# A change to a kernel

A Trainium2 kernel in raw Bass. Each change is traced through the code before it is run; then its result is given, and at the end why.

## The inputs

From the reference program:

~~~python
kernel_name = 'mk_pixart_resid_d1_seqx_r4_2f8f26'
~~~

The reference program's inputs, by name, type and shape:

~~~text
x: float32 [2, 1024, 256]
ctx_1024: float32 [2, 154, 256]
condB_tau: float32 [2]
fside_BxS2_0: float32 [2, 154]
L0_xcond_Wq: float32 [256, 256]
L0_xcond_bq: float32 [256]
L0_xcond_Wk: float32 [256, 256]
L0_xcond_bk: float32 [256]
L0_xcond_Wv: float32 [256, 256]
L0_xcond_bv: float32 [256]
L0_xcond_Wo: float32 [256, 256]
L0_xcond_bo: float32 [256]
L0_ffn_router_w: float32 [256, 8]
L0_ffn_router_b: float32 [8]
L0_ffn_w1: float32 [8, 256, 2048]
L0_ffn_b1: float32 [8, 2048]
L0_ffn_w2: float32 [8, 1024, 256]
L0_ffn_b2: float32 [8, 256]
~~~

## The kernel

This version passes the check below. Parts that the changes do not touch are left out, as marked.

~~~python
from contextlib import ExitStack
import numpy as np
import concourse.bass as bass
from concourse import mybir
ALU = mybir.AluOpType
ACT = mybir.ActivationFunctionType
AX_X = mybir.AxisListType.X
F32 = mybir.dt.float32
BF16 = mybir.dt.bfloat16
I32 = mybir.dt.int32
U32 = mybir.dt.uint32
P = 128
BATCH, SEQ, DIM = 2, 1024, 256
# ... lines 14 to 18 left out
EXPERTS, HIDDEN = 8, 1024
# ... lines 20 to 22 left out
TILES = TOKENS // P
# ... lines 24 to 26 left out
TPC = CHUNK // P
KD = DIM // P
GROUPS = HEADS // 4
PIECE = 32
PIECES = P // PIECE
WHOLE_TILES = 13
MIXED_TILES = 5
SLOT_TILES = WHOLE_TILES + MIXED_TILES
MIXED_AT = (3, 6, 9, 12, 15)
WHOLE_SLOTS = P * WHOLE_TILES
MIXED_PIECES = MIXED_TILES * PIECES
QUARTERS = 4
HQ = HIDDEN // QUARTERS
KH = HQ // P
# ... lines 41 to 47 left out
HEADS_PER_BANK = BANK // CTX
# ... lines 49 to 52 left out
EXPERT_W = KD * 2 * HQ + KH * DIM
# ... lines 54 to 60 left out
Q_AT = {1: (-1, 2), 2: (-1, 11), 3: (0, 9)}
TURN_X, PROJECT_0, PROJECT_1, LESS_HIGH_0, LESS_HIGH_1, LESS_MID_0, LESS_MID_1 = 0, 2, 4, 5, 6, 8, 9
HALF = HEADS // KD
PAIRS = len(Q_PARTS)
PROBS = 6
# ... lines 66 to 74 stand in the diff
ARGMAX_AT = {0: (CHUNKS_LAST, 2), 1: (CHUNKS_LAST, 6)}
RANK_AT = {0: (CHUNKS_LAST, 3), 1: (CHUNKS_LAST, 7)}
PLACE_AT = {0: (CHUNKS_LAST, 4), 1: (CHUNKS_LAST, 8)}
def constants():
    p = np.arange(P)
    parts = {
# ... lines 81 to 87 left out
        "slot_start": np.tile(P * np.arange(WHOLE_TILES), (P, 1)),
        "piece_start": np.tile(PIECE * np.arange(MIXED_PIECES), (P, 1)),
        "piece_back": np.tile((PIECE * (np.arange(MIXED_PIECES)[None, :] - np.arange(PIECES)[:, None])).reshape(1, -1), (P, 1)),
        "piece_lane": np.tile(PIECE * np.arange(PIECES), (P, 1)),
        "mixed_slot": P * np.arange(MIXED_TILES)[None, :] + p[:, None],
# ... lines 93 to 99 left out
    at, spans = 0, {}
# ... lines 101 to 106 left out
def build(nc, x, ctx_t, tau, delta, wq, bq, wk, bk, wv, bv, wo, bo, rw, rb, weights, b1, b2, const, ones, minus_ones, out,
# ... lines 108 to 110 left out
    with ctx:
        def sb(name, shape, dt=F32, stack=ctx):
            return stack.enter_context(nc.sbuf_tensor(name, shape, dt))
        def bank(name):
            return ctx.enter_context(nc.psum_tensor(name, [P, BANK], F32))
        def sem(name):
            return ctx.enter_context(nc.semaphore(name))
        consts = sb("consts", [P, CONSTANTS.shape[1]])
        slot_row = sb("slot_row", [P, 2, SLOT_TILES], U32)
        bias_row = sb("bias_row", [P, QUARTERS, MIXED_TILES], U32)
        tile_expert = sb("tile_expert", [1, WHOLE_TILES + MIXED_PIECES], I32)
# ... lines 122 to 127 left out
        b1_sb = sb("b1_sb", [P, QUARTERS * EXPERTS, HIDDEN_BLOCKS])
        b1_of = sb("b1_of", [P, WHOLE_TILES, QUARTERS, HIDDEN_BLOCKS])
        sb("first_experts", [P, EARLY_EXPERTS * EXPERT_W], stack=early)
# ... lines 131 to 190 left out
        before = sb("before", [P, CHUNKS, EXPERTS], BF16, early)
        chunk_count = sb("chunk_count", [P, EXPERTS], stack=early)
        place = sb("place", [P, TPC, EXPERTS], stack=early)
# ... lines 194 to 216 left out
        room_to_slot = sb("room_to_slot", [P, WHOLE_TILES], stack=early)
        lane_used = sb("lane_used", [P, PIECES], stack=early)
        lane_to_piece = sb("lane_to_piece", [P, PIECES, MIXED_PIECES], stack=early)
        unused = sb("unused", [P, SLOT_TILES], stack=early)
        spare = sb("spare", [P, 2, SLOT_TILES], stack=early)
        whole_ended = sb("whole_ended", [1, WHOLE_TILES, EXPERTS], stack=early)
        piece_ended = sb("piece_ended", [1, MIXED_PIECES, EXPERTS], stack=early)
        expert_f = sb("expert_f", [1, WHOLE_TILES + MIXED_PIECES], stack=early)
        mixed_ended = sb("mixed_ended", [P, MIXED_TILES, EXPERTS], stack=early)
        mixed_expert = sb("mixed_expert", [P, MIXED_TILES], stack=early)
# ... lines 227 to 240 stand in the diff
        piece_w1 = sb("piece_w1", [P, PIECES, KD * 2 * HQ])
        piece_w2 = sb("piece_w2", [P, PIECES, KH * DIM])
        b1_rows = nc.dram_tensor("b1_rows", (QUARTERS * EXPERTS, 2 * HQ), F32).ap()
        banks = [bank(f"bank{n}") for n in range(8)]
        score_ps, st_ps, o_ps, work_ps = banks[0:2], banks[2:4], banks[4:6], banks[6:8]
        h_ps, y_ps, xin_ps = banks[0:3], banks[3:6], banks[6:8]
# ... lines 247 to 257 left out
        s_b2 = sem("s_b2")
        b1_stored = sem("b1_stored")
        b1_turned = sem("b1_turned")
        b1_copied = sem("b1_copied")
        s_quarter = [sem(f"s_quarter{q}") for q in range(QUARTERS)]
# ... lines 263 to 271 left out
        gathered = [sem(f"gathered{n}") for n in range(GATHERS)]
# ... lines 273 to 338 left out
        rooms_done = sem("rooms_done")
        info_ready = sem("info_ready")
        routed = sem("routed")
        tables_done = sem("tables_done")
# ... lines 343 to 349 stand in the diff
        u_ready = sem("u_ready")
        w1_moved = sem("w1_moved")
        y_ready = sem("y_ready")
        y_added = sem("y_added")
        mixed_ready = sem("mixed_ready")
        w1_copied = sem("w1_copied")
# ... lines 356 to 364 stand in the diff
            return (c + 2) % 3
        def route_due(c, i, table):
            return [chunk for chunk, at in table.items() if (c, i) == at]
        def out_ps(t):
            n = t % TPC if t >= TILES - TPC else 0
            return (work_ps, score_ps, st_ps, o_ps)[n]
        def mixed(n):
            return n % SLOT_TILES in MIXED_AT
        def mixed_count(n):
            q, j = divmod(n, SLOT_TILES)
            return MIXED_TILES * q + sum(at <= j for at in MIXED_AT)
        def whole_count(n):
            return n + 1 - mixed_count(n)
        def tile_at(n):
            j = n % SLOT_TILES
            return WHOLE_TILES + MIXED_AT.index(j) if mixed(j) else whole_count(j) - 1
        def last_mixed(n):
            return max((i for i in range(n) if mixed(i)), default=None)
        def mixed_at(m):
            return m // MIXED_TILES * SLOT_TILES + MIXED_AT[m % MIXED_TILES]
        def whole_at(w):
            return [i for i in range(QUARTERS * SLOT_TILES) if not mixed(i)][w]
        def next_mixed(n):
            i = next((i for i in range(n + 1, QUARTERS * SLOT_TILES) if mixed(i)), None)
            back = -1 if last_mixed(n + 1) is None else last_mixed(n + 1)
            return (None, 0, 0) if mixed(n) or i is None else (i, n - back - 1, i - back - 1)
        def downs(n):
            first = [last_mixed(n)] if mixed(n) and last_mixed(n) is not None else []
            return first, [n - 2] if n >= 2 and not mixed(n - 2) else []
        steps_all = QUARTERS * SLOT_TILES
        down_order = sum((sum(downs(n), []) for n in range(steps_all)), [])
# ... lines 396 to 418 stand in the diff
            else:
                engine.wait_ge(u_ready, whole_count(n))
        STEPS = SCORE_BANKS * TPC
        SCHEDULE = [(c, i) for c in range(-1, CHUNKS) for i in range(STEPS)] + [(CHUNKS, 0), (CHUNKS, 1)]
        def due(c, i, step):
            chunk, n = divmod(STEPS * (c - 1) + i - step, STEPS)
# ... lines 425 to 427 left out
        def unit_due(c, i, lag):
            chunk, unit = divmod(STEPS * c + i - UNIT_AT - lag, STEPS)
# ... lines 430 to 434 left out
        def q_ps(c):
            return o_ps if c == 2 else work_ps
        def max_due(c, i):
            return [(c - at[0], m) for m, at in enumerate(MAX_AT) if i == at[1] and 0 <= c - at[0] < CHUNKS]
        def stack_at(h):
            return KD * (h % HALF) + h // HALF
        def score_step(i):
            bank_of, t = divmod(i, TPC)
            m, n = divmod(bank_of, HALF_BANKS)
            first = HEADS_PER_BANK * n
            return t, m, first, min(HEADS_PER_BANK, HALF - first)
# ... lines 446 to 448 left out
        def _(sp):
# ... lines 450 to 462 left out
            def load_first_q(m):
                for n, part in enumerate(Q_PARTS):
                    if part == 0:
                        continue
                    if n == Q_PARTS.index(1):
                        sp.wait_ge(first_mid, m + 1)
                    if n == Q_PARTS.index(2):
                        sp.wait_ge(first_low, m + 1)
                    sp.dma_start(q_rows(0, n)[:, m::KD, :], q_split[:, 0, m, part, :]).then_inc(first_q_loaded[m], 16)
            def load_q(c):
                if c >= 3:
                    sp.wait_ge(st_ready, UNITS * (c - 2))
                for n, part in enumerate(Q_PARTS):
                    if n == 0:
                        sp.wait_ge(q_high, KD * (c + 1))
                    if n == Q_PARTS.index(1):
                        sp.wait_ge(q_mid, KD * c)
                    if n == Q_PARTS.index(2):
                        sp.wait_ge(q_low, KD * c)
                    sp.dma_start(q_rows(c, n), q_split[:, c % 2, :, part, :]).then_inc(q_loaded[c], 16)
            def load_k(b):
                sp.wait_ge(k_split_done, b + 1)
                for n, part in enumerate(K_PARTS):
# ... lines 486 to 492 left out
            def load_experts(q, first, last):
                for e in range(first, last):
                    sp.dma_start(w_sb[:, (q % 2) * EXPERTS + e, :], weights[q, :, e, :]).then_inc(s_quarter[q], 16)
# ... lines 496 to 538 left out
            sp.dma_start(b2_sb[:, :, :].rearrange("p e n -> p (e n)"),
                         b2.rearrange("(o n) -> o n", o=1).to_broadcast([P, EXPERTS * DIM])).then_inc(s_b2, 16)
            sp.wait_ge(b1_copied, 1)
            sp.dma_start(b1_rows.rearrange("e (m n) -> (e m) n", n=P), b1_t[:, :]).then_inc(b1_stored, 16)
            for e in range(EXPERTS):
# ... lines 544 to 550 stand in the diff
            pool.memset(row_buf[:, 0, :], 0.0).then_inc(pool_ready, 1)
            pool.memset(minus_half[:, :], -0.5).then_inc(pool_ready, 1)
            pool.memset(k_stack[0:STACK, :, :, CTX:CTX_PAD], 0.0).then_inc(pool_ready, 1)
            pool.memset(v_main[:, :, :, :], 0.0).then_inc(pool_ready, 1)
            pool.memset(v_rest[:, :, :, :, :], 0.0).then_inc(pool_ready, 1)
            def power(var, rstd, mv, t0, n, signal):
                pool.tensor_scalar(var[:, t0:t0 + n], mv[:, t0:t0 + n, 1], EPS, None, ALU.add).then_inc(pool_step, 1)
                count[0] += 1
                pool.wait_ge(pool_step, count[0])
                pool.tensor_tensor(rstd[:, t0:t0 + n], var[:, t0:t0 + n], minus_half[:, 0:n],
                                   ALU.pow).then_inc(signal, 1)
            count = [0]
# ... lines 563 to 567 left out
            def add_bo(c):
# ... lines 569 to 572 left out
                pool.tensor_tensor(at, at, bo_sb[:, :].rearrange("p (o n) -> p o n", o=1).to_broadcast([P, TPC, DIM]),
                                   ALU.add).then_inc(x_biased, 1)
# ... lines 575 to 594 left out
            for b in range(BATCH):
                pool.wait_ge(v_copied, b + 1)
                pool.tensor_tensor(v_main[:, b, :, 0:HDIM], v_tmp[:, b, 0, :].rearrange("p (h d) -> p h d", d=HDIM),
                                   bv_sb[:, :].rearrange("p (h d) -> p h d", d=HDIM), ALU.add).then_inc(v_done, 1)
                pool.tensor_tensor(v_tmp[:, b, 1, :], v_tmp[:, b, 1, :], bv_sb[:, :], ALU.add).then_inc(v_biased, 1)
# ... lines 600 to 641 left out
                                   const_of("token_number")[:, t:t + 1], ALU.is_equal, ALU.mult).then_inc(last_hots, 1)
            pool.wait_ge(routed, 1)
            pool.wait_ge(zeros_stored, 16)
            for n in range(TPC):
                pool.wait_ge(rows_stored[n], 16 * CHUNKS)
# ... lines 647 to 712 stand in the diff
                        left.remove(i - last_quarter)
            for j in left:
                store_out(j)
            pool.wait_ge(s_out, 16 * SLOT_TILES)
        @block.tensor
        def _(pe):
            def keep_busy(n, ps):
                for _ in range(n):
                    pe.matmul(ps[:, :], warm[:, 0:P], warm[:, :], start=True, stop=True)
            pe.wait_ge(warm_ready, 1)
            keep_busy(WARM_UPS, st_ps[0])
# ... lines 724 to 752 left out
            def scores(c, i):
# ... lines 754 to 771 left out
                t, m, first, heads = score_step(i)
                if c == 0 and i >= BUSY_FROM:
                    keep_busy(1, score_bank(c, i))
                for n in range(heads):
                    at = KD * (first + n) + m
# ... lines 777 to 816 left out
            def values_rest(c, g):
# ... lines 818 to 823 left out
                pe.matmul(o_ps[group % 2][:, :], v_rest[:, c // 2, g, :, :].rearrange("p j n -> p (j n)"),
                          probs[:, UNITS_PER_GROUP * group % PROBS, :], start=True, stop=False,
                          skip_group_check=True).then_inc(pv_done, 1)
            def values(c, g):
# ... lines 828 to 830 left out
                for j in range(4):
                    pe.matmul(o_ps[group % 2][32 * j:32 * j + 32, :], v_main[:, c // 2, 4 * g + j, :],
                              probs[:, (n + j) % PROBS, :], start=False, stop=True,
                              skip_group_check=True).then_inc(pv_done, 1)
            def rank(c, ps):
# ... lines 836 to 853 left out
                for t in range(TPC - 1):
                    pe.matmul(ranks[:, EXPERTS * (t + 1):].rearrange("p (t e) -> p t e", e=EXPERTS), ones_b[:, :],
                              all_tiles(onehot_b[:, TPC * c + t, :], TPC - 1 - t), start=False, stop=False)
                pe.matmul(ranks.rearrange("p (t e) -> p t e", e=EXPERTS), ones_b[:, :], all_tiles(before[:, c, :], TPC),
# ... lines 858 to 863 stand in the diff
                        pe.wait_ge(last_hots, t - (TILES - TPC) + 1)
                    ins = pe.matmul(ps[:, 0:P], room_hot[:, t, :], token_at[:, t, :], start=(t == first), stop=(t == last - 1))
                ins.then_inc(signal, 1)
            def turn_o(t):
# ... lines 868 to 871 left out
                elif t > 0 and c < CHUNKS - 1:
# ... lines 873 to 882 left out
            def turn_on(t):
# ... lines 884 to 886 left out
                elif t % TPC >= 2 and t < TILES - TPC:
# ... lines 888 to 915 left out
            def route(t):
# ... lines 917 to 919 left out
                elif t < TILES - TPC:
# ... lines 921 to 940 left out
            project_k(1, o_ps)
# ... lines 942 to 952 left out
            keep_busy(BUSY_BEFORE_SCORES, score_ps[1])
# ... lines 954 to 979 left out
            keep_busy(BUSY_BEFORE_O, score_ps[1])
# ... lines 981 to 988 left out
            keep_busy(BUSY_BEFORE_FIRST, score_ps[1])
# ... lines 990 to 993 left out
            keep_busy(BUSY_BEFORE_RANK, o_ps[1])
# ... lines 995 to 997 left out
            keep_busy(BUSY_BEFORE_REST, o_ps[1])
            collect(TILES - TPC, TILES, work_ps[1], rest_ready)
            keep_busy(BUSY_BEFORE_ROOMS, o_ps[1])
            pe.wait_ge(rooms_done, 2)
            pe.matmul(st_ps[0][:, 0:WHOLE_TILES], room_tokens[:, :], room_to_slot[:, :], start=True, stop=True)
            for c in range(PIECES):
                for lane in range(PIECES):
                    ins = pe.matmul(st_ps[0][PIECE * c:PIECE * (c + 1), WHOLE_TILES:SLOT_TILES],
                                    room_tokens[:, PIECE * lane:PIECE * (lane + 1)], lane_to_piece[:, lane, c::PIECES],
                                    start=(lane == 0), stop=(lane == PIECES - 1))
            ins.then_inc(info_ready, 1)
            keep_busy(BUSY_BEFORE_FFN, o_ps[1])
            experts = [None] * WHOLE_TILES
            def load_expert(n):
                experts[n] = pe.value_load(tile_expert[0:1, n:n + 1], min_val=0, max_val=EXPERTS - 1)
            def expert_weights(n, first, last):
                which = n // SLOT_TILES % 2 * EXPERTS + experts[tile_at(n)]
                return w_sb[:, bass.ds(which, 1), first:last].rearrange("p o n -> p (o n)")
            def turn_in(j):
                pe.wait_ge(gathered[j % GATHERS], 16 * (j // GATHERS + 1))
                if j >= 2:
                    pe.wait_ge(xin_copied, j - 1)
                if j >= 4 and mixed(j - 4):
                    pe.wait_ge(ut_copied, mixed_count(j - 4))
                for k in range(KD):
                    ins = pe.transpose(xin_ps[j % 2][:, P * k:P * (k + 1)], slot_in[:, j % GATHERS, P * k:P * (k + 1)], ident)
                ins.then_inc(xin_ready, 1)
            def up(n):
                q, j = divmod(n, SLOT_TILES)
                if n >= RING and mixed(n - RING):
                    pe.wait_ge(biased, mixed_count(n - RING))
                elif n >= RING:
                    pe.wait_ge(u_ready, whole_count(n - RING))
# ... lines 1031 to 1042 stand in the diff
                                            slot_xt[:, tile_at(n), k, PIECE * c:PIECE * (c + 1)],
                                            piece_w1[:, c, 2 * HQ * k:2 * HQ * (k + 1)], start=(k == 0), stop=(k == KD - 1))
                else:
                    pe.wait_ge(w1_moved, whole_count(n))
                    for m in range(HIDDEN_BLOCKS):
                        for k in range(KD):
                            ins = pe.matmul(h_ps[j % RING][:, P * m:P * (m + 1)], w1_now[:, whole_count(n) % 2, k, P * m:P * (m + 1)],
                                            slot_xt[:, tile_at(n), k, :], start=(k == 0), stop=(k == KD - 1))
                ins.then_inc(h_ready, 1)
            def turn_u(n):
                pe.wait_ge(mixed_ready, mixed_count(n))
# ... lines 1054 to 1057 left out
                ins.then_inc(ut_ready, 1)
            def down(n):
                d = downs_before(n)
                if d >= RING:
                    pe.wait_ge(y_added, d - RING + 1)
# ... lines 1063 to 1069 stand in the diff
                                            mixed_ut[:, k, PIECE * c:PIECE * (c + 1)],
                                            piece_w2[:, c, DIM * k:DIM * (k + 1)], start=(k == 0), stop=(k == KH - 1))
                else:
                    pe.wait_ge(u_ready, whole_count(n))
                    for k in range(KH):
                        ins = pe.matmul(y_ps[d % RING][:, 0:DIM], act_ut[:, whole_count(n) % RING, k, :],
                                        expert_weights(n, at + DIM * k, at + DIM * (k + 1)), start=(k == 0), stop=(k == KH - 1))
                ins.then_inc(y_ready, 1)
            pe.wait_ge(tables_done, 1)
# ... lines 1079 to 1082 left out
            for n in range(QUARTERS * SLOT_TILES):
                mixed_down, whole_down = downs(n)
# ... lines 1085 to 1093 left out
                if n + 2 < WHOLE_TILES:
                    load_expert(n + 2)
                if n >= 1 and mixed(n - 1):
# ... lines 1097 to 1102 left out
        def _(act):
# ... lines 1104 to 1126 left out
            def load_first_high(m, pairs):
                act.wait_ge(q_high, m + 1)
                for n, part in enumerate(Q_PARTS):
# ... lines 1130 to 1148 left out
            def copy_o(c, g):
# ... lines 1150 to 1153 left out
                act.activation(attn_t[:, c % 2, g, :], o_ps[group % 2][:, :], ACT.Copy).then_inc(o_copied, 1)
# ... lines 1155 to 1214 left out
            def copy_in(j):
                act.wait_ge(xin_ready, j + 1)
                act.activation(slot_xt[:, tile_at(j), :, :].rearrange("p k n -> p (k n)"), xin_ps[j % 2][:, 0:DIM],
                               ACT.Copy).then_inc(xin_copied, 1)
            experts = [None] * (WHOLE_TILES + MIXED_PIECES)
            def load_expert(n):
                experts[n] = act.value_load(tile_expert[0:1, n:n + 1], min_val=0, max_val=EXPERTS - 1)
            def move_w1(n):
                q = n // SLOT_TILES
                act.wait_ge(s_quarter[q], 16 * EXPERTS)
                if q == 0:
                    load_expert(tile_at(n))
                if whole_count(n) > 2:
                    act.wait_ge(h_ready, whole_at(whole_count(n) - 3) + 1)
                act.activation(w1_now[:, whole_count(n) % 2, :, :].rearrange("p k n -> p (k n)"),
                               w_sb[:, bass.ds(q % 2 * EXPERTS + experts[tile_at(n)], 1), 0:KD * 2 * HQ].rearrange("p o n -> p (o n)"),
                               ACT.Copy).then_inc(w1_moved, 1)
            def copy_w1(n, c):
                q = n // SLOT_TILES
                at = WHOLE_TILES + PIECES * (tile_at(n) - WHOLE_TILES) + c
                act.wait_ge(s_quarter[q], 16 * EXPERTS)
                if q == 0:
                    load_expert(at)
                if last_mixed(n) is not None:
                    act.wait_ge(h_ready, last_mixed(n) + 1)
                act.activation(piece_w1[:, c, :], w_sb[:, bass.ds(q % 2 * EXPERTS + experts[at], 1), 0:KD * 2 * HQ].rearrange("p o n -> p (o n)"),
                               ACT.Copy).then_inc(w1_copied, 1)
            def gates(n):
# ... lines 1243 to 1245 left out
                if mixed(n):
                    act.wait_ge(biased, mixed_count(n))
                    act.activation(gate[:, n % 2, :, :], hidden[:, KH:2 * KH, :], ACT.Sigmoid).then_inc(gate_ready, 1)
                else:
                    act.wait_ge(h_ready, n + 1)
                    q = n // SLOT_TILES
                    if q == 0:
                        act.wait_ge(b1_placed, whole_count(n))
                    for m in range(KH):
                        ins = act.activation(gate[:, n % 2, m, :], h_ps[j % RING][:, P * (KH + m):P * (KH + m + 1)], ACT.Sigmoid,
                                             bias=b1_of[:, tile_at(n), q, KH + m:KH + m + 1])
                    ins.then_inc(gate_ready, 1)
            def copy_ut(n):
                act.wait_ge(ut_ready, mixed_count(n))
                if last_mixed(n) is not None:
                    act.wait_ge(y_ready, downs_before(last_mixed(n)) + 1)
                act.activation(mixed_ut[:, :, :].rearrange("p k n -> p (k n)"), xin_ps[n % 2][:, 0:DIM],
                               ACT.Copy).then_inc(ut_copied, 1)
            act.wait_ge(tables_done, 1)
# ... lines 1265 to 1268 left out
            copy_w1(mixed_at(0), 0)
            copy_in(0)
            copy_w1(mixed_at(0), 1)
            copy_in(1)
            for n in range(QUARTERS * SLOT_TILES):
                if 1 <= n and n + 1 < QUARTERS * SLOT_TILES and not mixed(n + 1):
# ... lines 1275 to 1281 stand in the diff
                gates(n)
        @block.vector
        def _(dve):
            count = [0]
            def step(ins):
                ins.then_inc(dve_step, 1)
                count[0] += 1
            def settle():
                dve.wait_ge(dve_step, count[0])
# ... lines 1291 to 1316 left out
            def rest_of_first_q(m):
                dve.wait_ge(q_high, m + 1)
                dve.scalar_tensor_tensor(q_rest[:, m, :], work_ps[m][:, :], bq_sb[:, m:m + 1], q_split[:, 0, m, 0, :],
                                         ALU.add, ALU.subtract).then_inc(q_rest_done, 1)
# ... lines 1321 to 1325 left out
            def scale_k(b, ps):
                for m in range(KD):
                    dve.wait_ge(k_ready, KD * b + m + 1)
                    ins = dve.tensor_scalar(k_full[:, b, m, :], ps[m][:, 0:CTX_PAD], bk_sb[:, m:m + 1], tau_sb[:, b:b + 1],
                                            ALU.add, ALU.mult)
# ... lines 1331 to 1351 left out
            scale_k(1, o_ps)
# ... lines 1353 to 1361 left out
            def maxes(c, i):
                n = STEPS * c + i
                t, m, first, k = score_step(i)
                dve.wait_ge(score_ready, n + 1)
                dve.tensor_reduce(row_max[:, c % 2, m, t, first:first + k],
# ... lines 1367 to 1384 left out
            def residual(t):
# ... lines 1386 to 1392 left out
                dve.tensor_tensor(row_buf[:, t % TPC, DIM:2 * DIM], out_ps(t)[0][:, 0:DIM], x_sb[:, t, :],
                                  ALU.add).then_inc(x2_done, 1)
# ... lines 1395 to 1403 left out
            def logits_of(t):
# ... lines 1405 to 1407 left out
                dve.tensor_tensor(logits[:, t, :], out_ps(t)[0][:, 0:EXPERTS], rb_sb[:, :], ALU.add).then_inc(logits_done, 1)
# ... lines 1409 to 1425 left out
            def count_before(c):
                dve.wait_ge(onehot_done, c)
                step(dve.tensor_reduce(chunk_count[:, :], onehot_b[:, TPC * (c - 1):TPC * c, :].rearrange("p t e -> p e t"),
                                       AX_X, ALU.add))
# ... lines 1430 to 1432 left out
                dve.tensor_tensor(before[:, c, :], before[:, c - 1, :], chunk_count[:, :], ALU.add).then_inc(before_done, 1)
            def place_of(c, ps):
                at = slice(TPC * c, TPC * (c + 1))
                dve.wait_ge(rank_ready, c + 1)
                dve.tensor_tensor(place[:, :, :], ps[:, 0:TPC * EXPERTS].rearrange("p (t e) -> p t e", e=EXPERTS),
                                  onehot_b[:, at, :], ALU.mult).then_inc(rank_read, 1)
                dve.wait_ge(rank_read, c + 1)
                step(dve.tensor_reduce(slot[:, at], place[:, :, :], AX_X, ALU.add))
                settle()
                step(dve.tensor_scalar(room[:, at], slot[:, at], -(P - 1) / 2, ROUND_AT, ALU.add, ALU.add))
# ... lines 1443 to 1492 left out
            step(dve.tensor_scalar(rounded[:, :], totals, (PIECE - 1) / 2, ROUND_PIECE, ALU.add, ALU.add))
# ... lines 1494 to 1496 left out
            step(dve.tensor_scalar(full[:, :], need, -(P - PIECE) / 2, ROUND_AT, ALU.add, ALU.add))
# ... lines 1498 to 1500 left out
            step(dve.scalar_tensor_tensor(nearly[:, :], wanted[:, 0:EXPERTS], float(P - PIECE), need, ALU.add, ALU.is_equal))
# ... lines 1502 to 1504 left out
            step(dve.tensor_tensor_scan(wanted_sum[:, 1:2 * EXPERTS + 1], const_of("one16"), wanted[:, :], 0.0, ALU.mult, ALU.add))
# ... lines 1506 to 1510 left out
            step(dve.tensor_tensor(whole, given[:, 0:EXPERTS], given[:, EXPERTS:2 * EXPERTS], ALU.add))
            settle()
            step(dve.tensor_tensor(short[:, :], need, whole, ALU.subtract))
            step(dve.tensor_tensor_scan(whole_end[:, :], const_of("one16")[:, 0:EXPERTS], whole, 0.0, ALU.mult, ALU.add))
# ... lines 1515 to 1518 left out
            step(dve.tensor_tensor_scan(pieces_end[:, :], const_of("one16")[:, 0:EXPERTS], in_pieces[:, :], 0.0, ALU.mult, ALU.add))
# ... lines 1520 to 1528 left out
            step(dve.tensor_reduce(room_plan[:, :], plan[:, :, :], AX_X, ALU.add))
            settle()
            step(dve.tensor_tensor(room_at[:, :], room_plan[:, :], const_of("within_room"), ALU.add))
# ... lines 1532 to 1540 left out
            dve.scalar_tensor_tensor(lane_to_piece[:, :, :], const_of("piece_back").rearrange("p (l u) -> p l u", l=PIECES),
                                     room_at[:, 2:3],
                                     lane_used[:, :].rearrange("p (l o) -> p l o", o=1).to_broadcast([P, PIECES, MIXED_PIECES]),
# ... lines 1544 to 1548 left out
            step(dve.tensor_tensor(whole_ended[:, :, :], starts(const_of("slot_start"), 1, WHOLE_TILES),
                                   ends(whole_end, 1, WHOLE_TILES), ALU.is_ge))
            step(dve.tensor_tensor(piece_ended[:, :, :], starts(const_of("piece_start"), 1, MIXED_PIECES),
                                   ends(pieces_end, 1, MIXED_PIECES), ALU.is_ge))
            settle()
            step(dve.tensor_reduce(expert_f[:, 0:WHOLE_TILES], whole_ended[:, :, :], AX_X, ALU.add))
            step(dve.tensor_reduce(expert_f[:, WHOLE_TILES:], piece_ended[:, :, :], AX_X, ALU.add))
            settle()
            dve.tensor_scalar(tile_expert[:, :], expert_f[:, :], float(EXPERTS - 1), None, ALU.min).then_inc(tables_done, 1)
            dve.wait_ge(rest_ready, 1)
            dve.wait_ge(first_copied, 1)
            dve.tensor_tensor(room_tokens[:, :], work_ps[1][:, 0:P], first_tokens[:, :], ALU.add).then_inc(rooms_done, 1)
# ... lines 1561 to 1569 left out
            dve.scalar_tensor_tensor(slot_row[:, :, :], both(token_of), -1.0, spare[:, :, :], ALU.add,
                                     ALU.add).then_inc(routed, 1)
            step(dve.tensor_tensor(mixed_ended[:, :, :], starts(const_of("mixed_slot"), P, MIXED_TILES),
                                   ends(pieces_end, P, MIXED_TILES), ALU.is_ge))
            settle()
            step(dve.tensor_reduce(mixed_expert[:, :], mixed_ended[:, :, :], AX_X, ALU.add))
            settle()
            for q in range(QUARTERS):
                ins = dve.tensor_scalar(bias_row[:, q, :], mixed_expert[:, :], float(EXPERTS - 1), float(EXPERTS * q), ALU.min, ALU.add)
            ins.then_inc(tables_done, 1)
            experts = [None] * (WHOLE_TILES + MIXED_PIECES)
            def load_expert(n):
                experts[n] = dve.value_load(tile_expert[0:1, n:n + 1], min_val=0, max_val=EXPERTS - 1)
            def bias(n):
                j = n % SLOT_TILES
# ... lines 1585 to 1593 stand in the diff
                if mixed(n):
                    if mixed_count(n) > 1:
                        dve.wait_ge(ut_ready, mixed_count(n) - 1)
                    dve.tensor_tensor(mixed_u[:, :], hidden[:, 0:KH, :].rearrange("p m n -> p (m n)"),
                                      gate[:, n % 2, :, :].rearrange("p m n -> p (m n)"), ALU.mult).then_inc(mixed_ready, 1)
                else:
                    if whole_count(n) > RING:
                        dve.wait_ge(y_ready, downs_before(whole_at(whole_count(n) - 1 - RING)) + 1)
                    if q == 0:
                        dve.wait_ge(b1_placed, whole_count(n))
                    for m in range(KH):
                        ins = dve.scalar_tensor_tensor(act_ut[:, whole_count(n) % RING, m, :], h_ps[j % RING][:, P * m:P * (m + 1)],
                                                       b1_of[:, tile_at(n), q, m:m + 1], gate[:, n % 2, m, :],
                                                       ALU.add, ALU.mult)
                    ins.then_inc(u_ready, 1)
            def add_y(n):
# ... lines 1610 to 1618 stand in the diff
                if last_mixed(n) is not None:
                    dve.wait_ge(h_ready, last_mixed(n) + 1)
                dve.wait_ge(s_quarter[0], 16 * EXPERTS)
                dve.tensor_copy(piece_w1[:, c, :], w_sb[:, bass.ds(experts[at], 1), 0:KD * 2 * HQ].rearrange("p o n -> p (o n)")
                                ).then_inc(w1_copied_dve, 1)
            def copy_w2(n, c):
                q = n // SLOT_TILES
                dve.wait_ge(s_quarter[q], 16 * EXPERTS)
                if last_mixed(n) is not None:
                    dve.wait_ge(y_ready, downs_before(last_mixed(n)) + 1)
                at = WHOLE_TILES + PIECES * (tile_at(n) - WHOLE_TILES) + c
                if q == 0 and experts[at] is None:
                    load_expert(at)
                dve.tensor_copy(piece_w2[:, c, :], w_sb[:, bass.ds(q % 2 * EXPERTS + experts[at], 1),
# ... lines 1633 to 1642 stand in the diff
                copy_w2(mixed_at(0), c)
            for n in range(QUARTERS * SLOT_TILES):
                mixed_down, whole_down = downs(n)
                for i in mixed_down:
# ... lines 1647 to 1663 stand in the diff
    import concourse.bacc as _bacc
    from concourse.bass_utils import run_bass_kernel_spmd as _run
    a = {name: np.ascontiguousarray(value) for name, value in inputs.items()}
    ctx_t = np.zeros((BATCH, DIM, CTX_PAD), np.float32)
    ctx_t[:, :, :CTX] = a["ctx_1024"].transpose(0, 2, 1)
    w1 = a["L0_ffn_w1"].reshape(EXPERTS, KD, P, 2, QUARTERS, HQ).transpose(4, 2, 0, 1, 3, 5)
    w2 = a["L0_ffn_w2"].reshape(EXPERTS, QUARTERS, KH, P, DIM).transpose(1, 3, 0, 2, 4)
    arrays = {
# ... lines 1672 to 1680 left out
        "weights": np.concatenate([w1.reshape(QUARTERS, P, EXPERTS, -1), w2.reshape(QUARTERS, P, EXPERTS, -1)], axis=3),
        "b1": a["L0_ffn_b1"].reshape(EXPERTS, 2, QUARTERS, KH, P).transpose(4, 2, 0, 1, 3).reshape(P, -1),
# ... lines 1683 to 1702 left out
~~~

## The check

Each version is built for the chip and then run in the instruction-level simulator with its race detector on. The run must end, and the outputs must be finite and agree with the reference within bounds. A version can fail by a data race, a semaphore race, a deadlock, NaN or inf, wrong values, a read of memory that it has not written, or a refusal by the build. The simulator fills memory that was never written with NaN and refuses most reads of bytes that still belong to an earlier tile. The race detector takes semaphore waits and drains, with what follows from them, as order. Queue order serves between TensorE's matmuls and transposes, except in the row-tile case below; on another engine it does not order a compute instruction's write after an earlier compute instruction's read, whatever the distance. It also counts as data races, when nothing orders them, two engines on one PSUM bank and 32-partition quadrant, reads included; two matmuls from different row tiles of one tiling mode into one bank and quadrant; and two Pool instructions in which different Q7 cores both read or both write the same 16 partitions, the cores being counted from each operand's start partition. A wait on an engine's compute instruction covers its earlier compute instructions. Most reads of SBUF or PSUM bytes last written under another tensor's name are refused, padding included.

## Change 1, to the kernel above

~~~diff
--- before.py
+++ after.py
@@ -66,9 +66,10 @@
 WARM_UPS = 20
 BUSY_BEFORE_SCORES, BUSY_FROM = 14, 4
 BUSY_BEFORE_O, BUSY_BEFORE_FIRST, BUSY_BEFORE_RANK = 5, 8, 4
-BUSY_BEFORE_REST, BUSY_BEFORE_ROOMS, BUSY_BEFORE_FFN = 10, 2, 18
-GATHERS = 4
+BUSY_BEFORE_REST, BUSY_BETWEEN_REST, BUSY_BEFORE_ROOMS, BUSY_BEFORE_FFN = 10, 3, 2, 16
+GATHERS = 7
 RING = 3
+B2_LAG = 11
 ROUND_AT = 1.5 * 2.0 ** 30
 ROUND_PIECE = 1.5 * 2.0 ** 28
 MAX_TILES = TOKENS // P
@@ -227,14 +228,14 @@
         early.close()
         w_sb = sb("w_sb", [P, 2 * EXPERTS, EXPERT_W])
         b2_sb = sb("b2_sb", [P, EXPERTS, DIM])
+        w1_now = sb("w1_now", [P, 2, KD, 2 * HQ])
         slot_in = sb("slot_in", [P, GATHERS, 2 * DIM])
-        w1_now = sb("w1_now", [P, 2, KD, 2 * HQ])
         hidden = sb("hidden", [P, HIDDEN_BLOCKS, P])
         gate = sb("gate", [P, 2, KH, P])
         act_ut = sb("act_ut", [P, RING, KH, P])
         y_acc = sb("y_acc", [P, SLOT_TILES, DIM])
         slot_xt = sb("slot_xt", [P, SLOT_TILES, KD, P])
-        bias_in = sb("bias_in", [P, 3, 2 * HQ])
+        bias_in = sb("bias_in", [P, 2, 2 * HQ])
         b2_in = sb("b2_in", [P, 2, DIM])
         mixed_u = sb("mixed_u", [P, HQ])
         mixed_ut = sb("mixed_ut", [P, KH, P])
@@ -343,7 +344,7 @@
         b1_placed = sem("b1_placed")
         xin_ready = sem("xin_ready")
         xin_copied = sem("xin_copied")
-        y_started = sem("y_started")
+        b2_added = sem("b2_added")
         h_ready = sem("h_ready")
         biased = sem("biased")
         gate_ready = sem("gate_ready")
@@ -356,9 +357,10 @@
         w1_copied_dve = sem("w1_copied_dve")
         w1_copied_pool = sem("w1_copied_pool")
         w2_copied = sem("w2_copied")
+        w2_copied_pool = sem("w2_copied_pool")
         ut_ready = sem("ut_ready")
         ut_copied = sem("ut_copied")
-        bias_gathered = [sem(f"bias_gathered{n}") for n in range(3)]
+        bias_gathered = [sem(f"bias_gathered{n}") for n in range(2)]
         b2_gathered = [sem(f"b2_gathered{n}") for n in range(2)]
         block = ctx.enter_context(nc.Block())
         def stack_slot(c):
@@ -396,23 +398,16 @@
         down_order += [last_mixed(steps_all), steps_all - 2, steps_all - 1]
         def downs_before(n):
             return down_order.index(n)
-        def act_pieces(n):
+        def w1_pieces(n, pieces):
             i, at, steps = next_mixed(n)
-            count = 0 if i is None or last_mixed(n) is None else 3 if i < SLOT_TILES else 2
-            return [(i, c) for c in range(count) if c * steps // count == at]
-        def dve_pieces(n):
-            i, at, steps = next_mixed(n)
-            return [(i, 3)] if i is not None and last_mixed(n) is not None and i < SLOT_TILES and at == 0 else []
-        def pool_pieces(n):
-            i, at, steps = next_mixed(n)
-            return [(i, c) for c in (2, 3) if i >= SLOT_TILES and at == c - 2] if i is not None else []
-        def w2_pieces(n, late):
+            if i is None or last_mixed(n) is None:
+                return []
+            return [(i, c) for k, c in enumerate(pieces) if k * steps // len(pieces) == at]
+        def w2_pieces(n, pieces):
             back = last_mixed(n + 1)
             if back is None or mixed_count(back) == 1:
                 return []
-            last = mixed_count(back) == QUARTERS * MIXED_TILES
-            places = ((0, False), (0, True), (1, False), (1, True)) if last else ((0, False), (0, True), (1, False), (2, False))
-            return [(back, c) for c, place in enumerate(places) if place == (n - back, late)]
+            return [(back, c) for k, c in enumerate(pieces) if k == n - back]
         def wait_gated(engine, n):
             if mixed(n):
                 engine.wait_ge(mixed_ready, mixed_count(n))
@@ -544,7 +539,9 @@
                 sp.wait_ge(xin_ready, 2 * e + 2)
                 load_experts(1, e, e + 1)
             for q in range(2, QUARTERS):
-                sp.wait_ge(y_ready, SLOT_TILES * (q - 1))
+                sp.wait_ge(y_ready, downs_before(SLOT_TILES * (q - 1) - 1) + 1)
+                sp.wait_ge(w2_copied, 2 + 2 * MIXED_TILES * (q - 1))
+                sp.wait_ge(w2_copied_pool, 2 * (MIXED_TILES * (q - 1) - 1))
                 load_experts(q, 0, EXPERTS)
         @block.gpsimd
         def _(pool):
@@ -647,66 +644,74 @@
             def gather(j):
                 if j >= GATHERS:
                     pool.wait_ge(xin_ready, j - GATHERS + 1)
-                    pool.wait_ge(y_started, j - GATHERS + 1)
+                    pool.wait_ge(y_added, downs_before(j - GATHERS) + 1)
                 pool.indirect_dma_start(slot_in[:, j % GATHERS, :], None, rows,
                                         bass.IndirectOffsetOnAxis(slot_row[:, 0, tile_at(j):tile_at(j) + 1], 0)).then_inc(gathered[j % GATHERS], 16)
-            def gather_bias(q, m):
-                at = MIXED_TILES * q + m
-                if at >= 3:
-                    pool.wait_ge(biased, at - 2)
-                pool.indirect_dma_start(bias_in[:, at % 3, :], None, b1_rows,
-                                        bass.IndirectOffsetOnAxis(bias_row[:, q, m:m + 1], 0)).then_inc(bias_gathered[at % 3], 16)
-            def gather_b2(m):
+            def gather_bias(n):
+                m = mixed_count(n) - 1
+                q, at = divmod(m, MIXED_TILES)
                 if m >= 2:
-                    pool.wait_ge(y_started, MIXED_AT[m - 2] + 1)
+                    pool.wait_ge(biased, m - 1)
+                pool.indirect_dma_start(bias_in[:, m % 2, :], None, b1_rows,
+                                        bass.IndirectOffsetOnAxis(bias_row[:, q, at:at + 1], 0)).then_inc(bias_gathered[m % 2], 16)
+            def gather_b2(j):
+                m = mixed_count(j) - 1
+                if m >= 2:
+                    pool.wait_ge(b2_added, MIXED_AT[m - 2] + 1)
                 pool.indirect_dma_start(b2_in[:, m % 2, :], None, b2.rearrange("(e n) -> e n", n=DIM),
                                         bass.IndirectOffsetOnAxis(bias_row[:, 0, m:m + 1], 0)).then_inc(b2_gathered[m % 2], 16)
-            experts = [None] * MIXED_PIECES
-            def copy_w1(n, c):
-                at = PIECES * (tile_at(n) - WHOLE_TILES) + c
-                q = n // SLOT_TILES
-                if q == 1:
-                    experts[at] = pool.value_load(tile_expert[0:1, WHOLE_TILES + at:WHOLE_TILES + at + 1], min_val=0, max_val=EXPERTS - 1)
-                pool.wait_ge(s_quarter[q], 16 * EXPERTS)
-                pool.wait_ge(h_ready, last_mixed(n) + 1)
-                pool.tensor_copy(piece_w1[:, c, :], w_sb[:, bass.ds(q % 2 * EXPERTS + experts[at], 1),
-                                                         0:KD * 2 * HQ].rearrange("p o n -> p (o n)")).then_inc(w1_copied_pool, 1)
-            def start_y(j):
-                pool.wait_ge(gathered[j % GATHERS], 16 * (j // GATHERS + 1))
-                now = slot_in[:, j % GATHERS, :]
+            def add_b2(j):
                 at = tile_at(j)
                 if mixed(j):
                     m = at - WHOLE_TILES
                     pool.wait_ge(b2_gathered[m % 2], 16 * (m // 2 + 1))
                     added = b2_in[:, m % 2, :]
                 else:
+                    pool.wait_ge(s_b2, 16)
                     expert = pool.value_load(tile_expert[0:1, at:at + 1], min_val=0, max_val=EXPERTS - 1)
                     added = b2_sb[:, bass.ds(expert, 1), :].rearrange("p o n -> p (o n)")
-                pool.tensor_tensor(y_acc[:, at, :], now[:, DIM:2 * DIM], added, ALU.add).then_inc(y_started, 1)
+                pool.wait_ge(y_added, downs_before(j) + 1)
+                pool.tensor_tensor(y_acc[:, at, :], y_acc[:, at, :], added, ALU.add).then_inc(b2_added, 1)
+            experts = [None] * MIXED_PIECES
+            def piece_weights(n, c, first, last):
+                at = PIECES * (tile_at(n) - WHOLE_TILES) + c
+                q = n // SLOT_TILES
+                if experts[at] is None:
+                    experts[at] = pool.value_load(tile_expert[0:1, WHOLE_TILES + at:WHOLE_TILES + at + 1], min_val=0, max_val=EXPERTS - 1)
+                pool.wait_ge(s_quarter[q], 16 * EXPERTS)
+                return w_sb[:, bass.ds(q % 2 * EXPERTS + experts[at], 1), first:last].rearrange("p o n -> p (o n)")
+            def copy_w1(n, c):
+                pool.wait_ge(h_ready, last_mixed(n) + 1)
+                pool.tensor_copy(piece_w1[:, c, :], piece_weights(n, c, 0, KD * 2 * HQ)).then_inc(w1_copied_pool, 1)
+            def copy_w2(n, c):
+                pool.wait_ge(y_ready, downs_before(last_mixed(n)) + 1)
+                pool.tensor_copy(piece_w2[:, c, :], piece_weights(n, c, KD * 2 * HQ, EXPERT_W)).then_inc(w2_copied_pool, 1)
             def store_out(j):
                 pool.wait_ge(y_added, downs_before(SLOT_TILES * (QUARTERS - 1) + j) + 1)
                 pool.indirect_dma_start(out, bass.IndirectOffsetOnAxis(slot_row[:, 1, tile_at(j):tile_at(j) + 1], 0), y_acc[:, tile_at(j), :],
                                         None).then_inc(s_out, 16)
             for j in range(GATHERS):
                 gather(j)
-            pool.wait_ge(tables_done, 2)
-            pool.wait_ge(b1_stored, 16)
-            pool.wait_ge(s_b2, 16)
-            for j in range(SLOT_TILES):
-                for m in range(MIXED_TILES):
-                    if j == MIXED_AT[m] - 2:
-                        gather_bias(0, m)
-                        gather_b2(m)
-                start_y(j)
-                if j + GATHERS < SLOT_TILES:
-                    gather(j + GATHERS)
+                if j == 3:
+                    pool.wait_ge(tables_done, 2)
+                    pool.wait_ge(b1_stored, 16)
+                    gather_bias(mixed_at(0))
             last_quarter = SLOT_TILES * (QUARTERS - 1)
             left = [n - last_quarter for n in down_order if n >= last_quarter]
-            for n in range(SLOT_TILES - 2, QUARTERS * SLOT_TILES):
-                for i, c in pool_pieces(n):
+            for n in range(QUARTERS * SLOT_TILES):
+                for i, c in w2_pieces(n, (2, 3)):
+                    copy_w2(i, c)
+                for i, c in w1_pieces(n, (2, 3)):
                     copy_w1(i, c)
-                if mixed(n + 2) and n + 2 >= SLOT_TILES and n + 2 < QUARTERS * SLOT_TILES:
-                    gather_bias((n + 2) // SLOT_TILES, MIXED_AT.index((n + 2) % SLOT_TILES))
+                if n + 2 < QUARTERS * SLOT_TILES and mixed(n + 2) and mixed_count(n + 2) > 1:
+                    gather_bias(n + 2)
+                if 0 <= n - B2_LAG + 2 < SLOT_TILES and mixed(n - B2_LAG + 2):
+                    gather_b2(n - B2_LAG + 2)
+                if 0 <= n - B2_LAG < SLOT_TILES:
+                    add_b2(n - B2_LAG)
+                for i in sum(downs(n), []):
+                    if i + GATHERS < SLOT_TILES:
+                        gather(i + GATHERS)
                 for i in sum(downs(n - 2), []):
                     if i >= last_quarter:
                         store_out(i - last_quarter)
@@ -858,6 +863,8 @@
                           start=False, stop=True).then_inc(rank_ready, 1)
             def collect(first, last, ps, signal):
                 for t in range(first, last):
+                    if t > TILES - TPC:
+                        keep_busy(BUSY_BETWEEN_REST, o_ps[1])
                     if t < TILES - TPC:
                         pe.wait_ge(hots_done, t + 1)
                     else:
@@ -1031,12 +1038,10 @@
                 if j == 0:
                     pe.wait_ge(s_quarter[q], 16 * EXPERTS)
                 if mixed(n):
-                    of_first = min(mixed_count(n), MIXED_TILES)
-                    of_others = mixed_count(n) - of_first
-                    pe.wait_ge(w1_copied, 3 * of_first - 1 + 2 * of_others)
-                    pe.wait_ge(w1_copied_dve, of_first + 1)
-                    if of_others:
-                        pe.wait_ge(w1_copied_pool, 2 * of_others)
+                    pe.wait_ge(w1_copied, 2 * mixed_count(n))
+                    pe.wait_ge(w1_copied_dve, 2)
+                    if mixed_count(n) > 1:
+                        pe.wait_ge(w1_copied_pool, 2 * (mixed_count(n) - 1))
                     for c in range(PIECES):
                         for k in range(KD):
                             ins = pe.matmul(h_ps[j % RING][PIECE * c:PIECE * (c + 1), :],
@@ -1063,7 +1068,9 @@
                 at = KD * 2 * HQ
                 if mixed(n):
                     pe.wait_ge(ut_copied, mixed_count(n))
-                    pe.wait_ge(w2_copied, PIECES * mixed_count(n))
+                    pe.wait_ge(w2_copied, 2 + 2 * mixed_count(n))
+                    if mixed_count(n) > 1:
+                        pe.wait_ge(w2_copied_pool, 2 * (mixed_count(n) - 1))
                     for c in range(PIECES):
                         for k in range(KH):
                             ins = pe.matmul(y_ps[d % RING][PIECE * c:PIECE * (c + 1), 0:DIM],
@@ -1275,7 +1282,7 @@
                     move_w1(n + 1)
                 if n + 2 < SLOT_TILES:
                     copy_in(n + 2)
-                for i, c in act_pieces(n):
+                for i, c in w1_pieces(n, (0, 1)):
                     copy_w1(i, c)
                 if n >= 1 and mixed(n - 1):
                     copy_ut(n - 1)
@@ -1585,9 +1592,9 @@
                 dve.wait_ge(h_ready, n + 1)
                 if mixed_count(n) > 1:
                     dve.wait_ge(mixed_ready, mixed_count(n) - 1)
-                dve.wait_ge(bias_gathered[(mixed_count(n) - 1) % 3], 16 * ((mixed_count(n) - 1) // 3 + 1))
+                dve.wait_ge(bias_gathered[(mixed_count(n) - 1) % 2], 16 * ((mixed_count(n) - 1) // 2 + 1))
                 dve.tensor_tensor(hidden[:, :, :].rearrange("p m n -> p (m n)"), h_ps[j % RING][:, :],
-                                  bias_in[:, (mixed_count(n) - 1) % 3, :], ALU.add).then_inc(biased, 1)
+                                  bias_in[:, (mixed_count(n) - 1) % 2, :], ALU.add).then_inc(biased, 1)
             def gated(n):
                 q, j = divmod(n, SLOT_TILES)
                 dve.wait_ge(gate_ready, n + 1)
@@ -1610,9 +1617,12 @@
                 j = n % SLOT_TILES
                 d = downs_before(n)
                 dve.wait_ge(y_ready, d + 1)
+                start = y_acc[:, tile_at(n), :]
                 if n < SLOT_TILES:
-                    dve.wait_ge(y_started, j + 1)
-                dve.tensor_tensor(y_acc[:, tile_at(n), :], y_ps[d % RING][:, 0:DIM], y_acc[:, tile_at(n), :], ALU.add).then_inc(y_added, 1)
+                    start = slot_in[:, j % GATHERS, DIM:2 * DIM]
+                elif n < 2 * SLOT_TILES:
+                    dve.wait_ge(b2_added, j + 1)
+                dve.tensor_tensor(y_acc[:, tile_at(n), :], y_ps[d % RING][:, 0:DIM], start, ALU.add).then_inc(y_added, 1)
             def copy_w1(n, c):
                 at = WHOLE_TILES + PIECES * (tile_at(n) - WHOLE_TILES) + c
                 load_expert(at)
@@ -1633,10 +1643,12 @@
                                                         KD * 2 * HQ:].rearrange("p o n -> p (o n)")).then_inc(w2_copied, 1)
             dve.wait_ge(s_b1, 16)
             dve.wait_ge(tables_done, 2)
-            for w in range(WHOLE_TILES):
+            def place_b1(w):
                 load_expert(w)
                 dve.tensor_copy(b1_of[:, w, :, :], b1_sb[:, :, :].rearrange("p (q e) m -> p q e m", q=QUARTERS)[:, :, bass.ds(experts[w], 1), :]
                                 .rearrange("p q o m -> p q (o m)")).then_inc(b1_placed, 1)
+            place_b1(0)
+            place_b1(1)
             copy_w1(mixed_at(0), 2)
             copy_w1(mixed_at(0), 3)
             for c in range(PIECES):
@@ -1647,17 +1659,13 @@
                     add_y(i)
                 if mixed(n):
                     bias(n)
-                for i, c in w2_pieces(n, False):
-                    copy_w2(i, c)
                 gated(n)
                 for i in whole_down:
                     add_y(i)
-                for i, c in dve_pieces(n):
-                    copy_w1(i, c)
-                for i, c in w2_pieces(n, True):
+                if n + 2 < SLOT_TILES and not mixed(n + 2):
+                    place_b1(whole_count(n + 2) - 1)
+                for i, c in w2_pieces(n, (0, 1)):
                     copy_w2(i, c)
-                if n == SLOT_TILES + 2:
-                    dve.wait_ge(y_started, SLOT_TILES)
             for i in down_order[-3:]:
                 add_y(i)
 def kernel(**inputs):
~~~

### Trace

1. The diff, hunk by hunk.
 - Constants: `GATHERS` 4 to 7, new `BUSY_BETWEEN_REST`, `B2_LAG = 11`.
 - Buffers: `w1_now` now precedes `slot_in`; `slot_in` has 7 slots, `bias_in` 2.
 - Semaphores: `y_started` becomes `b2_added`; new `w2_copied_pool`; two `bias_gathered`.
 - Helpers: one `w1_pieces` and a new `w2_pieces`, each taking a piece tuple.
 - SP: waits before loading quarters 2 and 3.
 - Pool: `start_y` goes; `add_b2` and `copy_w2` come; the gathers move into the 72-step loop.
 - PE: `keep_busy` inside `collect` on `o_ps[1]`; new counts in `up` and `down`.
 - ACT: pieces 0 and 1.
 - DVE: `bias` modulo 2, `add_y` from `slot_in`, `place_b1` spread out, `copy_w2` for pieces 0 and 1.

2. Space. `HQ` = 256, `KD` = `KH` = 2, `EXPERT_W` = 1536. `slot_in` grows by 3·512·4 = 6144 bytes and `bias_in` shrinks by 2048, net 4096. The printed late tensors are: `w_sb` 98304, `b2_sb` 8192, `w1_now` 8192, `slot_in` 14336, `hidden` 2048, `gate` 2048, `act_ut` 3072, `y_acc` 18432, `slot_xt` 18432, `bias_in` 4096, `b2_in` 2048, `mixed_u` and `mixed_ut` 2048, `piece_w1` 16384, `piece_w2` 8192. They total 205824. The Trainium skill's SBUF page gives about 208 KiB usable, 212992. The `consts` width and lines 122-127 are left out, so the total cannot be closed; about 7000 bytes remain for them and for some 1.6 KiB of printed small tables.

3. Overlay. Do the moved late tensors now lie on early ones still in use? `slot_in` moves up 8192 bytes, and gathers 0 to 3 start after `routed`, while DVE still uses `mixed_ended`, `mixed_expert` and `pieces_end`. Gathers 4 to 6 follow `pool.wait_ge(tables_done, 2)`. The early layout is mostly left out, as are ACT's lines 1265-1268, so this stays an open risk and not a finding.

4. Order of downs. By `downs`: n=2 gives 0, n=3 gives 1, n=4 gives 2, n=6 gives 3 and 4, n=7 gives 5, n=9 gives 6 and 7, n=18 gives 16, n=19 gives 17, n=20 gives 18, n=21 gives 15 and 19. Hence `downs_before(17)` = 16 and `downs_before(15)` = 18.

5. `gather(j)` for j ≥ 7. Is the slot free, and does Pool issue it in time? It waits `xin_ready` j-6 (transposes read) and `y_added` at `downs_before(j-7)+1` (DVE has read the second half). Gather 7 goes out at Pool n=2 after down 0; gather 10 at n=6 after down 3; gather 13 at n=9 after down 6; gathers 16 and 17 at n=12. ACT's `copy_in(n + 2)` first wants tile 10 at step 8, tile 13 at step 11, tile 16 at step 14. Each gather needs only downs of an earlier step, so no cycle appears. Lines 1085-1093, with the exact PE places, are left out. The per-slot `gathered` count rises only after PE has waited for the former one.

6. `add_y` for n < 18. Who orders DVE's read of `slot_in` after the DMA? PE waits `gathered` in `turn_in`, and DVE waits the later `y_ready`. One operand is in PSUM and one in SBUF, which is legal. The first write of each `y_acc` tile is DVE's, so nothing unwritten is read.

7. `add_b2(j)` runs at Pool n = j+11, after `y_added` for j. In the second quarter `add_y` waits `b2_added` j+1 at DVE step about j+20. For j=15 Pool stands at n=26 and needs `y_added` 19, from step 21; DVE needs 16 at step 39. In quarters 3 and 4 the same tile returns 18 downs later, and PE's wait `d - RING + 1` on `y_added` followed by `y_ready` orders DVE's read after its older write. Pool has no PSUM operand here.

8. `gather_b2` runs at n = j+9, two steps before its add. m=2 (j=9) at n=18 waits `b2_added` 4, met by `add_b2(3)` at n=14. `b2_gathered[0]` then goes to 32 only after its 16 was consumed. `gather_bias` for m=2 (j=9) at n=7 waits `biased` 1, and DVE waits `bias_gathered[0]` 32; m=19 waits `biased` 18. Parities and counts match.

9. W1 counts. ACT copies pieces 0 and 1 of mixed 0, and two per later mixed tile: `2 * mixed_count(n)`. DVE gives 2 once; Pool gives 2 per later one. Between 3 and 6, steps = 2, so k=0 falls at n=4 and k=1 at n=5. Between 15 and 21, steps = 5 gives n=16 and n=18. None is skipped. Every copy waits `h_ready` of the last mixed tile, so the `piece_w1` overwrite is ordered.

10. W2 counts. DVE makes 4 first, then 2 for each later mixed: `2 + 2 * mixed_count`. At the 20th that is 42 = 4 + 38, and Pool has 38. Pieces fall at n=back and back+1; for 69 these are 69 and 70, inside the loop. Copies wait `y_ready` of the last mixed down, which PE issues in step `back`, before the copied piece is needed at the next mixed step. Could Pool stall PE? At n=7 Pool waits for down 5, issued at PE step 7, before the piece of n=8 that up(9) needs. ACT moves W1 at most one step ahead, so no cycle shows.

11. SP reload of `w_sb`. For q=2: `y_ready` 17 covers all whole downs and, through PE's waits, all W1 copies of quarter 0. Mixed tile 15's W2 comes from `w2_copied` 12 = 4+8 and `w2_copied_pool` 8. For q=3 the counts are 22 and 18. All readers are covered. Pool's `copy_w1(21, 2)` at n=16 needs quarter 1, whose last load needs `xin_ready` 16; the gathers for that were issued by n=12, so no cycle.

12. `place_b1`. Two first, then n=0 places w=2, n=2 places w=3, and n=15 places w=12. ACT's `b1_placed` wait for tile n is met at DVE step n-2 at the latest. `experts` for the initial pieces are set by `copy_w1` or by the `is None` load. Pool's value loads follow its `tables_done` 2.

13. The `b1_stored` wait now sits after gather 3. Formerly gather 4 also came after `b1_stored`, so no new dependency on later tiles arises.

14. `keep_busy` in `collect` acts at t=13 to 15 and writes `o_ps[1]`, while the open group is in `work_ps[1]`, another bank. The PSUM page limits a `first_mm` clear to its own bank. `keep_busy(BUSY_BEFORE_REST, o_ps[1])` stands directly before that `collect`, so `o_ps[1]` is already overwritten there; a reader in left-out lines cannot be excluded beyond that.

15. Weighing. The printed counts, slot reuse and cross-engine orders close. The riskiest new access is DVE's `slot_in` read in `add_y`, closed by `pool.wait_ge(y_added, downs_before(j - GATHERS) + 1)` and by PE's `gathered` wait. What remains is the unseen overlay (a possible data race) and the space margin. The forecast is a pass.

Verdict before the run: it passes the check (chance of passing: 68 in 100).

### Result

The version passed the check. It also gave the right result on a Trainium2 chip.

## Why change 1 passed

A near version failed with a data race:

~~~text
RaceCondition: Single-core race (core 0)
WRITE(w_sb) without proper synchronization with prior op READ(w_sb) which is Pool instruction #133, but this WRITE is only synchronized with Pool instructions through #128. The current op is SDMA packets on HWDGE queue of SP (qSPDynamicHW) engines 0,1,2,3,4,5,6,7,8,9,10,11,12,13,14,15 (#97 on engine 0).
Prior Instruction I-747 :  PL TensorCopy out=[dt.float32@piece_w2_set+1536:[[2048, 128], [1, 512]]] in=[dt.float32@w_sb_set:R[Pool_tmp_752][[24576, 128], [1, 512]]]  update:S[w2_copied_pool]++1
[cut]
~~~

From that version to this one:

~~~diff
--- before.py
+++ after.py
@@ -540,5 +540,7 @@
                 load_experts(1, e, e + 1)
             for q in range(2, QUARTERS):
-                sp.wait_ge(y_ready, SLOT_TILES * (q - 1))
+                sp.wait_ge(y_ready, downs_before(SLOT_TILES * (q - 1) - 1) + 1)
+                sp.wait_ge(w2_copied, 2 + 2 * MIXED_TILES * (q - 1))
+                sp.wait_ge(w2_copied_pool, 2 * (MIXED_TILES * (q - 1) - 1))
                 load_experts(q, 0, EXPERTS)
         @block.gpsimd
~~~

The tightest spot is SP's reload of `w_sb`: `load_experts(q, 0, EXPERTS)` for q=2 overwrites the half holding quarter 0. Its readers are whole downs on PE, W1 copies, and W2 copies on DVE and now Pool.

In the near version SP waited only `sp.wait_ge(y_ready, SLOT_TILES * (q - 1))`, 18 for q=2. By `down_order`, count 18 ends with the down of tile 18. The down of mixed tile 15, which waits for that tile's W2 copies, is index 18 and needs count 19. So no wait covered Pool's W2 copies for tile 15. The message shows this kind of pair: an SP DMA write of `w_sb` against Pool's TensorCopy into `piece_w2_set+1536`, which is piece 3 (3·512). It does not name the tile; likely it is tile 15, or tile 33 for q=3, which is short in the same way (36 against 37).

This version waits `y_ready` 17, through the down of tile 17, the last whole reader. It also waits for `w2_copied` 12 = 4 + 8 and `w2_copied_pool` 8 = 4·2; for q=3, 22 and 18. W1 copies are covered through PE's waits in `up`. The deciding rule, from the check and the message, is that a DMA's write needs waits or drains, with what follows from them, covering every earlier compute instruction that reads the same bytes.

The trace in hindsight. The forecast was right. Step 11 decided it: it recounts the three SP waits and finds all readers covered, which is what the near version lacked.

Step 7 is false in "In quarters 3 and 4 the same tile returns 18 downs later": `down_order` ends with 69, 70, 71, so tile 69 returns 15 downs after 51 (index 69 against 54), and 70 and 71 return 19 after. Its conclusion stands. Step 9 is too wide in "Every copy waits `h_ready` of the last mixed tile": the four copies for tile 3 have no earlier mixed tile and do not wait for it, and they overwrite no earlier piece. Step 10's "ACT moves W1 at most one step ahead" holds for `move_w1` only: ACT's `copy_w1` takes piece 0 of tile 21 at n=16.

Steps 2 and 3 rested on left-out lines. The pass settles that the build found space and that the detector reported no overlay race. The correct chip output does not prove race freedom. Step 14 also leaned on unseen readers of `o_ps[1]`; none was reported.

To carry over. When a copy moves to another engine and a completion count stands in for its reads, recount in actual issue order which item that count ends at, and wait on the copying engine's own semaphore where it falls short.
